# A change to a kernel

A Trainium2 kernel in raw Bass. Each change is traced through the code before it is run; then its result is given, and at the end why.

## The inputs

The reference program's inputs, by name, type and shape:

~~~text
L0_attn_x: float32 [4, 1024, 1024]
L0_attn_wq_w: float32 [1024, 1024]
L0_attn_wq_b: float32 [1024]
L0_attn_wk_w: float32 [1024, 256]
L0_attn_wk_b: float32 [256]
L0_attn_wv_w: float32 [1024, 256]
L0_attn_wv_b: float32 [256]
L0_attn_wo_w: float32 [1024, 1024]
L0_attn_wo_b: float32 [1024]
L0_ffn_router_w: float32 [4, 1024]
L0_ffn_A: float32 [4, 16, 1024]
L0_ffn_B: float32 [4, 1024, 16]
L0_c: float32 [4, 1024]
L0_wmod: float32 [1024, 6144]
~~~

## The kernel

This version passes the check below. Parts that the changes do not touch are left out, as marked.

~~~python
from contextlib import ExitStack
import concourse.bass as bass
from concourse import mybir
ALU = mybir.AluOpType
ACT = mybir.ActivationFunctionType
F32 = mybir.dt.float32
F32R = mybir.dt.float32r
BF16 = mybir.dt.bfloat16
AX_X = mybir.AxisListType.X
P = 128
EPS = 1e-5
GATE_FLOOR = 0.25
def is_int(i, value):
    return isinstance(i, int) and i == value
def adaln_block(nc, x, w_q, w_k, w_v, w_o, b_q, b_k, b_v, b_o, lora_in, lora_out, c_t, w_mod, ident_in, earlier_in, out):
    NTOK, D = x.shape
    NB = c_t.shape[2]
    S = NTOK // NB
    KT = D // P
    NKV = w_k.shape[1]
    HD = 32
    REP = D // NKV
    G = NKV // HD
    E = 4
    R = lora_out.shape[0] // E
    BLK = 512
    NBLK = NTOK // BLK
    KVT = NKV // P
    assert S == 2 * BLK and REP * HD == P and KT == 8 and NBLK == 8 and G == 8
    NIT = NB * G
    q_hi_d = nc.dram_tensor("q_hi_d", (NIT, P, S), F32, kind="Internal").ap()
    q_lo_d = nc.dram_tensor("q_lo_d", (NIT, P, S), F32, kind="Internal").ap()
    k_hi_d = nc.dram_tensor("k_hi_d", (NIT * HD, S), F32, kind="Internal").ap()
    k_lo_d = nc.dram_tensor("k_lo_d", (NIT * HD, S), F32, kind="Internal").ap()
    v_d = nc.dram_tensor("v_d", (NIT, P, S // P, HD), F32, kind="Internal").ap()
    att_d = nc.dram_tensor("att_d", (NIT, P, S), F32, kind="Internal").ap()
    mod_raw_d = nc.dram_tensor("mod_raw_d", (4, NB, D), F32, kind="Internal").ap()
    mod_gate_d = nc.dram_tensor("mod_gate_d", (4, NB, D), F32, kind="Internal").ap()
    with ExitStack() as whole:
        def keep(name, shape, dt):
            return whole.enter_context(nc.sbuf_tensor(name, shape, dt))
        ident = keep("ident", [P, P], F32)
        project(nc, x, w_q, w_k, w_v, b_q, b_k, b_v, c_t, w_mod, ident_in, ident,
                q_hi_d, q_lo_d, k_hi_d, k_lo_d, v_d, mod_raw_d, mod_gate_d)
        wo_hi = keep("wo_hi", [P, KT, D], F32R)
        wo_lo = keep("wo_lo", [P, KT, D], F32R)
        attend(nc, w_o, ident, wo_hi, wo_lo, q_hi_d, q_lo_d, k_hi_d, k_lo_d, v_d, att_d)
        finish(nc, x, b_o, lora_in, lora_out, earlier_in, ident, wo_hi, wo_lo, att_d, mod_raw_d, mod_gate_d, out)
def project(nc, x, w_q, w_k, w_v, b_q, b_k, b_v, c_t, w_mod, ident_in, ident,
            q_hi_d, q_lo_d, k_hi_d, k_lo_d, v_d, mod_raw_d, mod_gate_d):
    NTOK, D = x.shape
    NB = c_t.shape[2]
    KT = D // P
    NKV = w_k.shape[1]
    KVT = NKV // P
    HD = 32
    G = NKV // HD
    NW = D + 2 * NKV
# ... lines 59 to 67 stand in the diff
    OBANKS = 4
# ... lines 69 to 82 stand in the diff
        return hf if is_int(i, -1) else kt % 2
    def w_count(ch):
        return 16 * MOD_CHUNKS // SLOTS + sum(16 if c < KT else 32 for c in range(ch + 1) if c % SLOTS == ch % SLOTS)
    def events(prepare, modulate):
        seen = []
# ... lines 88 to 93 stand in the diff
                seen += PREPARE.get(g, [])
        return seen
    def blocks(eng, do):
        do(0, 0, 0, events(True, True), 0)
        with eng.Fori(0, NBLK // 2 - 1) as n:
            do(n * 2 + 1, n, 1, events(True, False), None)
            do(n * 2 + 2, n + 1, 0, events(True, True), n + 1)
        do(NBLK - 1, NB - 1, 1, events(False, False), None)
    with ExitStack() as ctx:
        def sb(name, shape, dt):
            return ctx.enter_context(nc.sbuf_tensor(name, shape, dt))
        def sem(name):
            return ctx.enter_context(nc.semaphore(name))
        w_hi = sb("w_hi", [P, KT, NW], F32R)
        w_lo = sb("w_lo", [P, KT, NW], F32R)
        h_hi = sb("h_hi", [P, 2, KT, BLK], F32R)
        h_lo = sb("h_lo", [P, 2, KT, BLK], F32R)
        xn = sb("xn", [P, HT, D], F32)
        stage = sb("stage", [P, SLOTS, D], F32)
        h_f = sb("h_f", [P, 2, HALF], F32)
        side = sb("side", [P, 3 * BLK + 4 * HALF], F32)
        o_hi = sb("o_hi", [P, 2, BLK], F32R)
        o_lo = sb("o_lo", [P, 2, BLK], F32R)
        cs = sb("cs", [P, KT, NB], F32)
        ce = sb("ce", [P, KT, NB], F32)
        cr = sb("cr", [P, KT, NB], F32)
        c_rep = sb("c_rep", [P, KT, 32], F32)
# ... lines 121 to 138 stand in the diff
        w_hi_done = sem("w_hi_done")
        wq_lo_done = sem("wq_lo_done")
        wkv_lo_done = sem("wkv_lo_done")
        mod_step = sem("mod_step")
        c_exp = sem("c_exp")
        c_step = sem("c_step")
        c_done = sem("c_done")
        x_in = sem("x_in")
        x1_in = sem("x1_in")
        stats_done = sem("stats_done")
        std_done = sem("std_done")
        xn_ready = sem("xn_ready")
        waited = sem("waited")
        ln_step = sem("ln_step")
        turned = sem("turned")
        h_ready = sem("h_ready")
        h_hi_done = sem("h_hi_done")
        h_lo_done = sem("h_lo_done")
        o_ready = sem("o_ready")
        o_taken = sem("o_taken")
# ... lines 159 to 165 stand in the diff
        w_mod_t = w_mod.rearrange("(k p) n -> p k n", p=P)
        xn1 = side[:, BLK:BLK + HT * D].rearrange("p (t d) -> p t d", t=HT)
        def normed(i, hf):
            return xn1 if is_int(i, -1) and hf == 1 else xn
        with nc.Block() as block:
            @block.sync
            def _(sp):
                def fetch(half):
                    if not is_int(half, 0):
                        sp.wait_ge(turned, half * KT)
                    sp.dma_start(xn[:, :, :], x[bass.ds(half * HALF, HALF), :].rearrange("(t p) d -> p t d", p=P))\
                      .then_inc(x_in, 16)
                sp.dma_start(cs[:, :, :], c_t).then_inc(small_in, 16)
# ... lines 179 to 185 stand in the diff
                        sp.dma_start(xn1, x[HALF:2 * HALF, :].rearrange("(t p) d -> p t d", p=P))\
                          .then_inc(x1_in, 16)
                    if ch >= SLOTS:
                        sp.wait_ge(stage_used, ch - SLOTS + 1)
                    sp.dma_start(stage[:, ch % SLOTS, :], w_mod_t[:, ch // 2, (ch % 2) * D:(ch % 2 + 1) * D])\
                      .then_inc(stage_in[ch % SLOTS], 16)
                for ch in range(W_CHUNKS):
                    slot = ch % SLOTS
                    if ch == KT + SLOTS:
                        fetch(2)
                    if ch < SLOTS:
                        sp.wait_ge(stage_used, MOD_CHUNKS - SLOTS + ch + 1)
                    elif ch - SLOTS < KT:
                        sp.wait_ge(wq_lo_done, ch - SLOTS + 1)
                    else:
                        sp.wait_ge(wkv_lo_done, ch - SLOTS - KT + 1)
                    rows = slice((ch % KT) * P, (ch % KT + 1) * P)
                    if ch < KT:
                        sp.dma_start(stage[:, slot, :], w_q[rows, :]).then_inc(stage_in[slot], 16)
                    else:
                        sp.dma_start(stage[:, slot, 0:NKV], w_k[rows, :]).then_inc(stage_in[slot], 16)
                        sp.dma_start(stage[:, slot, NKV:2 * NKV], w_v[rows, :]).then_inc(stage_in[slot], 16)
                def do(i, b, par, evs, vec):
                    cols = slice(par * BLK, (par + 1) * BLK)
                    for ev in evs:
                        if ev == ("fetch", 0) and is_int(i, 0):
# ... lines 212 to 236 stand in the diff
                            sp.wait_ge(stage_used, vec * (2 * SLOTS) + (MOD_CHUNKS + ev[1] * SLOTS))
                            for s in range(SLOTS):
                                sp.dma_start(stage[:, s, :],
                                             w_mod_t[:, ev[1] * SLOTS + s, bass.ds(vec * D + 2 * D, D)])\
                                  .then_inc(stage_in[s], 16)
                        elif ev == ("mod", 1):
                            sp.wait_ge(row_ready, vec + 1)
                            for j in range(4):
                                src = slice(32 * j, 32 * j + 25, 8)
                                for d, t in ((mod_raw_d, mrow), (mod_gate_d, mgate)):
                                    dst = d.rearrange("v b n -> (v b) n")[bass.ds(vec * NB, NB),
                                                                          j * HALF:(j + 1) * HALF]
                                    sp.dma_start(dst, t[src, :]).then_inc(row_out, 16)
# ... lines 250 to 260 stand in the diff
                    act.wait_ge(stage_in[slot], w_count(ch))
                    cols = slice(0, D) if ch < KT else slice(D, NW)
                    nc.scalar.copy(w_hi[:, kt, cols], stage[:, slot, 0:cols.stop - cols.start])\
                      .then_inc(w_hi_done, 1)
                def do(i, b, par, evs, vec):
                    for ev in evs:
                        if ev[0] == "stats":
                            half = i * 2 + (2 + ev[1])
                            act.wait_ge(stats_done, half + 1)
                            nc.scalar.activation(std[:, :], mv[:, :, 1], ACT.Sqrt, bias=eps[:, 0:1])\
                              .then_inc(std_done, 1)
                        elif ev[0] == "w":
                            weights(ev[1])
                        elif ev[0] == "turn":
                            hf, kt = ev[1:]
                            tile = tile_at(i, hf, kt)
                            if kt == 0 and hf == 0 and not is_int(i, -1):
                                act.wait_ge(o_ready, i * NG)
# ... lines 279 to 289 stand in the diff
            def _(pool):
                def weights(ch):
                    slot, kt = ch % SLOTS, ch % KT
                    pool.wait_ge(w_hi_done, ch + 1)
                    nc.gpsimd.tensor_tensor(w_lo[:, kt, D:NW], stage[:, slot, 0:NW - D],
                                            w_hi[:, kt, D:NW].bitcast(F32),
                                            ALU.subtract).then_inc(wkv_lo_done, 1)
                def do(i, b, par, evs, vec):
                    for ev in evs:
                        if ev[0] == "turn":
                            hf, kt = ev[1:]
                            tile = tile_at(i, hf, kt)
                            cols = slice(hf * HALF, (hf + 1) * HALF)
                            pool.wait_ge(h_hi_done, tile + 1)
                            nc.gpsimd.tensor_tensor(h_lo[:, 1 - par, kt, cols], h_f[:, bank_at(i, hf, kt), :],
                                                    h_hi[:, 1 - par, kt, cols].bitcast(F32), ALU.subtract)\
# ... lines 306 to 314 stand in the diff
                do(-1, -1, 1, FIRST, None)
                blocks(pool, do)
            @block.vector
            def _(dve):
                nc.vector.memset(eps[:, :], EPS)
                dve.wait_ge(c_exp, 1)
                nc.vector.tensor_scalar(cr[:, :, :], ce[:, :, :], 1.0, None, ALU.add).then_inc(c_step, 1)
                dve.wait_ge(c_step, 1)
                nc.vector.reciprocal(ce[:, :, :], cr[:, :, :]).then_inc(c_step, 1)
                dve.wait_ge(c_step, 2)
                nc.vector.tensor_tensor(cr[:, :, :], cs[:, :, :], ce[:, :, :], ALU.mult).then_inc(c_step, 1)
                dve.wait_ge(c_step, 3)
                nc.vector.tensor_copy(c_rep[:, :, :].rearrange("p k (b r) -> p k b r", b=NB),
                                      cr[:, :, :].unsqueeze(3).broadcast_to([P, KT, NB, 8])).then_inc(c_done, 1)
                def do(i, b, par, evs, vec):
                    for ev in evs:
                        if ev[0] == "stats":
                            half = i * 2 + (2 + ev[1])
                            xs = normed(i, ev[1])
                            if not is_int(i, -1):
                                dve.wait_ge(x_in, half * 16)
                            else:
                                dve.wait_ge(x1_in if ev[1] else x_in, 16)
                            for t in range(HT):
                                for c in range(2):
                                    last = nc.vector.bn_stats(stats[:, t, c, :], xs[:, t, c * 512:(c + 1) * 512])
# ... lines 341 to 343 left out
                            for t in range(HT):
                                last = nc.vector.bn_aggr(mv[:, t, :], stats[:, t, :, :].rearrange("p c s -> p (c s)"))
                            last.then_inc(stats_done, 1)
                        elif ev[0] == "norm":
# ... lines 348 to 356 left out
                        elif ev[0] == "shift":
                            dve.wait_ge(stage_used, MOD_CHUNKS)
                            nc.vector.tensor_copy(o_f[:, 0, :], m_ps[:, :]).then_inc(mod_step, 1)
                            dve.wait_ge(mod_step, 2)
                            m = t_ps[:, 0, :].rearrange("p (c v j b r) -> p v j c b r", c=KT // 2, v=2, j=2, b=NB)
                            nc.vector.tensor_copy(shift[:, :, :].rearrange("p (j c) b -> p j c b", j=2),
                                                  m[:, 0, :, :, :, 0])
                            nc.vector.tensor_scalar(scale1[:, :, :].rearrange("p (j c) b -> p j c b", j=2),
                                                    m[:, 1, :, :, :, 0], 1.0, None, ALU.add).then_inc(mod_step, 1)
                            dve.wait_ge(mod_step, 3)
                        elif ev[0] == "w" and ev[1] < KT:
                            ch = ev[1]
                            dve.wait_ge(w_hi_done, ch + 1)
                            nc.vector.tensor_tensor(w_lo[:, ch, 0:D], stage[:, ch % SLOTS, :],
                                                    w_hi[:, ch, 0:D].bitcast(F32), ALU.subtract)\
                              .then_inc(wq_lo_done, 1)
                        elif ev[0] == "turn":
                            hf, kt = ev[1:]
                            tile = tile_at(i, hf, kt)
                            bank = bank_at(i, hf, kt)
                            dve.wait_ge(turned, tile + 1)
                            if not (is_int(i, -1) and kt == 0):
                                dve.wait_ge(h_lo_done, tile - 1)
                            at = b + par
                            nc.vector.tensor_scalar(h_f[:, bank, :], t_ps[:, bank, 0:HALF],
                                                    scale1[:, kt, bass.ds(at, 1)], shift[:, kt, bass.ds(at, 1)],
                                                    ALU.mult, ALU.add).then_inc(h_ready, 1)
                        elif ev[0] == "group":
# ... lines 385 to 400 stand in the diff
                            nc.vector.tensor_copy(mrow[:, :], m_ps[:, 0:HALF]).then_inc(row_step, 1)
                            dve.wait_ge(row_step, vec * 3 + 1)
                            nc.vector.tensor_scalar(mmax[:, :], mrow[:, :], GATE_FLOOR, None, ALU.max)
                            nc.vector.tensor_scalar(mmin[:, :], mrow[:, :], -GATE_FLOOR, None, ALU.min)\
                              .then_inc(row_step, 1)
                            dve.wait_ge(row_step, vec * 3 + 2)
                            nc.vector.scalar_tensor_tensor(mmax[:, :], mrow[:, :], 0.0, mmax[:, :], ALU.is_ge, ALU.mult)
                            nc.vector.scalar_tensor_tensor(mmin[:, :], mrow[:, :], 0.0, mmin[:, :], ALU.is_lt, ALU.mult)\
                              .then_inc(row_step, 1)
                            dve.wait_ge(row_step, vec * 3 + 3)
                            nc.vector.tensor_tensor(mgate[:, :], mmax[:, :], mmin[:, :], ALU.add).then_inc(row_ready, 1)
                do(-1, -1, 1, FIRST, None)
                blocks(dve, do)
            @block.tensor
            def _(pe):
                pe.wait_ge(c_done, 1)
                for kt in range(KT):
                    for v in range(2):
                        ch = 2 * kt + v
                        pe.wait_ge(stage_in[ch % SLOTS], 16 * (ch // SLOTS + 1))
                    for j in range(4):
                        last = nc.tensor.matmul(m_ps[32 * j:32 * j + 32, :], c_rep[:, kt, :],
# ... lines 423 to 425 left out
                def first_groups(kt):
                    pe.wait_ge(h_lo_done, 2 * kt + 2)
                    pe.wait_ge(wq_lo_done, kt + 1)
                    for g in range(OBANKS):
                        for n, (h, w) in enumerate(((h_hi, w_hi), (h_hi, w_lo), (h_lo, w_hi))):
                            last = nc.tensor.matmul(o_ps[:, g, :], w[:, kt, g * P:(g + 1) * P], h[:, 0, kt, :],
# ... lines 432 to 434 left out
                def do(i, b, par, evs, vec):
                    for ev in evs:
                        if ev[0] == "turn":
# ... lines 438 to 442 left out
                                pe.wait_ge(h_ready, tile - 1)
                            for t in range(HT):
                                last = nc.tensor.transpose(t_ps[:, bank_at(i, hf, kt), t * P:(t + 1) * P],
                                                           normed(i, hf)[:, t, kt * P:(kt + 1) * P], ident[:, :])
                            last.then_inc(turned, 1)
                        elif ev[0] == "shift":
                            pe.wait_ge(mod_step, 1)
                            for c in range(KT // 2):
                                last = nc.tensor.transpose(t_ps[:, 0, c * P:(c + 1) * P],
                                                           o_f[:, 0, c * P:(c + 1) * P], ident[:, :])
                            last.then_inc(mod_step, 1)
                            pe.wait_ge(mod_step, 3)
                        elif ev[0] == "w":
                            if 2 <= ev[1] <= KT + 1:
                                first_groups(ev[1] - 2)
                        elif ev[0] == "group" and is_int(i, 0) and ev[1] < OBANKS:
                            pass
                        elif ev[0] == "group":
                            g = ev[1]
                            if g == 0:
                                pe.wait_ge(h_lo_done, i * (2 * KT) + 2 * KT)
                            if is_int(i, 0) and g == QG:
# ... lines 465 to 482 stand in the diff
                                pe.wait_ge(row_ready, vec)
                            for s in range(SLOTS):
                                pe.wait_ge(stage_in[s], vec * 32 + (stage_base[s] + 16 * (part + 1)))
                                for j in range(4):
                                    last = nc.tensor.matmul(m_ps[32 * j:32 * j + 32, 0:HALF],
                                                            c_rep[:, part * SLOTS + s, :],
                                                            stage[:, s, j * HALF:(j + 1) * HALF],
                                                            start=(part == 0 and s == 0),
                                                            stop=(part == 1 and s == SLOTS - 1))
                                last.then_inc(stage_used, 1)
                stage_base = [w_count(W_CHUNKS - SLOTS + slot) for slot in range(SLOTS)]
                do(-1, -1, 1, FIRST, None)
                blocks(pe, do)
def attend(nc, w_o, ident, wo_hi, wo_lo, q_hi_d, q_lo_d, k_hi_d, k_lo_d, v_d, att_d):
    NIT, _, S = q_hi_d.shape
    HD = 32
    REP = P // HD
    KT = w_o.shape[0] // P
    D = w_o.shape[1]
    SCALE = float(HD) ** -0.5
    QW = 512
    NQW = S // QW
# ... lines 505 to 509 left out
    STACK = 3 * HD
# ... lines 511 to 522 left out
    START_STEPS = [3, 3, 3, 3, 3, 3, 2, 2]
# ... lines 524 to 526 left out
    def beside(pair, slot, s):
        if is_int(pair, 0):
            at = sum(START_STEPS[:s])
            part = START_PLAN[at:at + START_STEPS[s]]
# ... lines 531 to 534 left out
    with ExitStack() as ctx:
        def sb(name, shape, dt):
            return ctx.enter_context(nc.sbuf_tensor(name, shape, dt))
        def ps(name, shape):
            return ctx.enter_context(nc.psum_tensor(name, shape, F32))
        def sem(name):
            return ctx.enter_context(nc.semaphore(name))
        q_st = sb("q_st", [ROWS, QR, HEADS, S], F32R)
        k_st = sb("k_st", [ROWS, 2, S], F32R)
        v_sb = sb("v_sb", [P, 2, NKT, HD], F32)
        p_t = sb("p_t", [P, NKT, REP, QW], F32)
        p_sum = sb("p_sum", [P, 2, REP, QW], F32)
        ones = sb("ones", [P, HD], F32)
# ... lines 548 to 591 left out
        with nc.Block() as block:
            @block.sync
            def _(sp):
                def load_q(pair, slot):
                    for row, src in ((0, q_hi_d), (1, q_lo_d), (2, q_hi_d)):
                        sp.dma_start(q_st[row * HD:(row + 1) * HD, slot, :, :].bitcast(F32),
                                     src.rearrange("i (j d) s -> (i j) d s", d=HD)[bass.ds(pair * HEADS, HEADS)]
                                     .rearrange("j d s -> d j s")).then_inc(q_in[slot], 16)
                def load_k(it, u):
                    for row, src in ((0, k_hi_d), (1, k_hi_d), (2, k_lo_d)):
                        sp.dma_start(k_st[row * HD:(row + 1) * HD, u, :].bitcast(F32), src[bass.ds(it * HD, HD), :])\
                          .then_inc(k_in[u], 16)
                def load_v(it, u):
                    sp.dma_start(v_sb[:, u, :, :], v_d.rearrange("i p t c -> (i p) t c")[bass.ds(it * P, P)])\
# ... lines 606 to 612 left out
                def store(pair, par):
                    sp.wait_ge(a_ready, pair + 1)
                    for h in range(NQW):
                        sp.dma_start(att_d.rearrange("i p s -> (i p) s")[bass.ds(pair * (HEADS * HD), HEADS * HD),
                                                                         h * QW:(h + 1) * QW],
                                     a_sb[h * HEADS * HD:(h + 1) * HEADS * HD, par, :]).then_inc(a_out[par], 16)
# ... lines 619 to 621 left out
                for part in range(2):
                    ks = slice(part * KT // 2, (part + 1) * KT // 2)
                    sp.dma_start(p_t[:, ks, 0:D // QW, :],
# ... lines 625 to 649 left out
            def _(pool):
                nc.gpsimd.memset(ones[:, :], 1.0).then_inc(consts, 1)
                for k in range(KT):
                    pool.wait_ge(wo_hi_done, k + 1)
                    nc.gpsimd.tensor_tensor(wo_lo[:, k, :], p_t[:, k, 0:D // QW, :].rearrange("p j n -> p (j n)"),
                                            wo_hi[:, k, :].bitcast(F32), ALU.subtract).then_inc(wo_lo_done, 1)
                def do(pair, slot, it):
                    total = p_sum[:, slot % 2, :, :]
                    for kt in range(1, SUMMED):
# ... lines 659 to 666 left out
                        nc.gpsimd.tensor_tensor(total, before, p_t[:, kt, :, :], ALU.add).then_inc(sum_done, 1)
                pairs(pool, do)
            @block.scalar
            def _(act):
                for k in range(KT):
                    act.wait_ge(wo_in[k // (KT // 2)], 16)
                    nc.scalar.copy(wo_hi[:, k, :], p_t[:, k, 0:D // QW, :].rearrange("p j n -> p (j n)"))\
# ... lines 674 to 679 left out
                def take_num(pair):
# ... lines 681 to 683 left out
                    nc.scalar.copy(num_sb[:, :], num_ps[:, :]).then_inc(num_taken, 1)
# ... lines 685 to 706 left out
            def _(dve):
# ... lines 708 to 720 left out
                def divide(pair, par, piece):
# ... lines 722 to 725 left out
                    elif piece == 1:
                        dve.wait_ge(den_taken, pair + 1)
                        nc.vector.reciprocal(rden_c[:, :], den_t[:, :, 0]).then_inc(rden_step, 1)
                    elif piece == 2:
# ... lines 730 to 734 left out
                    else:
                        dve.wait_ge(rden_step, pair * 2 + 2)
                        dve.wait_ge(num_taken, pair + 1)
                        if not below(pair, 2):
                            dve.wait_ge(a_out[par], (pair - par) * (8 * NQW))
                        nc.vector.tensor_tensor(a_sb[:, par, :], den_ps[:, :], num_sb[:, :], ALU.mult)\
# ... lines 741 to 762 left out
            def _(pe):
# ... lines 764 to 778 left out
                def turn_max(pair, slot):
# ... lines 780 to 782 left out
                    elif not is_int(pair, 0):
                        pe.wait_ge(den_taken, pair - 1)
                    nc.tensor.matmul(m_ps, mx[:, slot % 2, :], ident[:, :], start=True, stop=True)\
# ... lines 786 to 795 left out
                def add_num(pair, slot, s):
# ... lines 797 to 802 left out
                    for c in range(REP):
                        last = nc.tensor.matmul(num_ps[c * HD:(c + 1) * HD, :], v_sb[:, slot // 2, s, :],
                                                p_t[:, s, c, :], start=s == 0, stop=s == NKT - 1)
                    last.then_inc(num_done, 1)
                def add_den(pair, s):
# ... lines 808 to 812 left out
                    for c in range(REP):
                        last = nc.tensor.matmul(den_ps[c * HD:(c + 1) * HD, :], ones[:, :], p_t[:, s, c, :],
                                                start=s == SUMMED, stop=False)
                    last.then_inc(den_done, 1)
                def add_sum(pair, par):
                    pe.wait_ge(sum_done, pair * SUMS + SUMS)
                    for c in range(REP):
                        last = nc.tensor.matmul(den_ps[c * HD:(c + 1) * HD, :], ones[:, :], p_sum[:, par, c, :],
# ... lines 821 to 855 left out
def finish(nc, x, b_o, lora_in, lora_out, earlier_in, ident, wo_hi, wo_lo, att_d, mod_raw_d, mod_gate_d, out):
    NTOK, D = x.shape
    KT = D // P
    NB = mod_raw_d.shape[1]
    G = att_d.shape[0] // NB
    E = 4
# ... lines 862 to 864 left out
    NT = NTOK // P
    TPB = NT // NB
    HW = 512
    XR = 4
    with ExitStack() as ctx:
        def sb(name, shape, dt):
            return ctx.enter_context(nc.sbuf_tensor(name, shape, dt))
        def ps(name, shape):
            return ctx.enter_context(nc.psum_tensor(name, shape, F32))
        def sem(name):
            return ctx.enter_context(nc.semaphore(name))
        ga = sb("ga", [P, NB, D], F32)
        up_w = sb("up_w", [2 * ER, D], F32)
        up_hi = sb("up_hi", [2 * ER, NB, D], F32R)
        up_lo = sb("up_lo", [2 * ER, NB, D], F32R)
        up_f = sb("up_f", [2 * ER, D], F32)
# ... lines 881 to 885 left out
        bo = sb("bo", [P, D], F32)
# ... lines 887 to 890 left out
        x_sb = sb("x_sb", [P, 4, D], F32)
        x1 = sb("x1", [P, XR, D], F32)
        xn = sb("xn2", [P, D], F32)
        h_t = sb("h_t", [P, 2, KT, P], F32)
        stats = sb("stats2", [P, 2, 6], F32)
# ... lines 896 to 911 left out
        o_ps = ps("o2_ps", [P, 2, D])
        t_ps = ps("t2_ps", [P, D])
# ... lines 914 to 930 left out
        o_taken = sem("o2_taken")
# ... lines 932 to 951 left out
        def slots(eng, do):
# ... lines 953 to 957 left out
            for t in range(LAG):
                do(NT + t, NB, t)
        LAG = 4
        def tile_of(slot, b, t, lag):
            if isinstance(slot, int) and not 0 <= slot - lag < NT:
                return None
            return slot - lag, (b if t >= lag else b - 1), (t - lag) % TPB
        def batch(table, b):
            return table[:, bass.ds(b, 1), :].rearrange("p b n -> p (b n)")
        with nc.Block() as block:
            @block.sync
            def _(sp):
                for u in range(XR):
                    sp.sem_inc(y_out[u], 16)
                def tables(slot):
                    if slot == 0:
                        sp.dma_start(bo[:, :], b_o[0, :].partition_broadcast(P)).then_inc(bo_in, 16)
                    if slot == 1:
# ... lines 976 to 978 left out
                        for b in range(NB):
                            sp.dma_start(ga[:, b, :], mod_gate_d[0, b, :].partition_broadcast(P)).then_inc(ga_in, 16)
                    if slot == 2:
# ... lines 982 to 985 left out
                        for b in range(NB):
                            sp.dma_start(up_hi[:, b, :].bitcast(F32), mod_gate_d[3, b, :].partition_broadcast(2 * ER))\
                              .then_inc(lora_loaded, 16)
                def do(slot, b, t):
                    now = tile_of(slot, b, t, 0)
                    if now:
# ... lines 992 to 995 left out
                        src = att_d.rearrange("i p s -> (i p) s")[bass.ds(b * (G * P), G * P), t * P:(t + 1) * P]
# ... lines 997 to 999 left out
                        sp.dma_start(x_sb[:, t % 4, :], x[bass.ds(T * P, P), :]).then_inc(x_in[t % 4], 16)
# ... lines 1001 to 1007 left out
                def store(old):
                    T, _, t = old
                    sp.wait_ge(y_ready, T * 2 + 2)
                    sp.dma_start(out[bass.ds(T * P, P), :], x1[:, t % XR, :]).then_inc(y_out[t % XR], 16)
                slots(sp, both)
                store((NT - 1, NB - 1, TPB - 1))
                for u in range(XR):
                    sp.wait_ge(y_out[u], 16 * NT // XR + 16)
# ... lines 1016 to 1044 left out
            def _(act):
                def do(slot, b, t):
                    now = tile_of(slot, b, t, 0)
                    if now:
# ... lines 1049 to 1053 left out
                        nc.scalar.copy(a_hi[:, u, :, :], a_f[:, u, :, :]).then_inc(a_hi_done, 1)
                    now = tile_of(slot, b, t, 2)
                    if now:
                        act.wait_ge(var_done, now[0] + 1)
                        nc.scalar.activation(std[:, :], mv[:, 1:2], ACT.Sqrt, bias=eps[:, 0:1]).then_inc(std_done, 1)
# ... lines 1059 to 1063 left out
                    if now:
# ... lines 1065 to 1067 left out
                        for kt in range(KT):
                            last = nc.scalar.activation(h_t[:, tt % 2, kt, :], t_ps[:, kt * P:(kt + 1) * P],
                                                        ACT.Identity, bias=batch(shift2, bb)[:, kt:kt + 1],
# ... lines 1071 to 1073 left out
                    if now:
# ... lines 1075 to 1078 left out
                        nc.scalar.copy(gmid_t[:, tt % 2, :], g_ps[:, MID_T])
                        nc.scalar.copy(gmid_f[ER:2 * ER, :], g_ps[ER:2 * ER, MID_T]).then_inc(gmid_taken, 1)
# ... lines 1081 to 1083 left out
            def _(dve):
# ... lines 1085 to 1088 left out
                nc.vector.tensor_scalar(scale2[:, :, :].rearrange("p b k -> p (b k)"), t_ps[:, P:P + NB * KT],
                                        1.0, None, ALU.add).then_inc(mod_ready, 1)
                dve.wait_ge(ga_in, 16 * NB)
                def do(slot, b, t):
                    now = tile_of(slot, b, t, 2)
                    if now:
# ... lines 1095 to 1099 left out
                        nc.vector.tensor_tensor(xs, o_ps[:, tt % 2, :], bo[:, :], ALU.add).then_inc(o_taken, 1)
                        dve.wait_ge(o_taken, T + 1)
# ... lines 1102 to 1104 left out
                        nc.vector.tensor_tensor(xs, xs, x_sb[:, tt % 4, :], ALU.add).then_inc(x1_ready, 1)
                        dve.wait_ge(x1_ready, T + 1)
                        for c in range(2):
                            last = nc.vector.bn_stats(stats[:, c, :], xs[:, c * HW:(c + 1) * HW])
# ... lines 1109 to 1111 left out
                        nc.vector.bn_aggr(mv[:, :], stats[:, :, :].rearrange("p c s -> p (c s)")).then_inc(var_done, 1)
# ... lines 1113 to 1120 left out
                    if late:
                        add(late, 1)
# ... lines 1123 to 1130 left out
                    if mids:
                        T = mids[0]
                        at = [0]
                        if is_int(T, 0):
                            dve.wait_ge(lora_loaded, LORA_LOADS)
                        def step(ins):
                            at[0] += 1
                            ins.then_inc(r_step, 1)
                            dve.wait_ge(r_step, T * STEPS + at[0])
# ... lines 1140 to 1143 left out
                        rows = logit.unsqueeze(2).broadcast_to([P, E, E])
                        cols = logit.unsqueeze(1).broadcast_to([P, E, E])
                        nc.vector.tensor_tensor(above[:, :, :], cols, rows, ALU.is_gt)
                        nc.vector.tensor_tensor(tied[:, :, :], cols, rows, ALU.is_equal)
# ... lines 1148 to 1150 left out
                        step(nc.vector.tensor_tensor(above[:, :, :], above[:, :, :], tied[:, :, :], ALU.add))
                        step(nc.vector.tensor_reduce(rank[:, :], above[:, :, :], AX_X, ALU.add))
                    now = tile_of(slot, b, t, 4)
                    if now:
                        add(now, 0)
                    if mids:
# ... lines 1157 to 1161 left out
                        assert at[0] == STEPS
# ... lines 1163 to 1169 left out
                def add(now, half):
# ... lines 1171 to 1173 left out
                    nc.vector.tensor_tensor(x1[:, tt % XR, cols], d_ps[:, :], x1[:, tt % XR, cols], ALU.add)\
                      .then_inc(y_ready, 1)
                slots(dve, do)
                add((NT - 1, NB - 1, TPB - 1), 1)
            @block.tensor
            def _(pe):
                def project_half(now, half):
# ... lines 1181 to 1183 left out
                    if half == 0:
                        pe.wait_ge(a_lo_done, T + 1)
                        if not (is_int(T, 0) or is_int(T, 1)):
                            pe.wait_ge(o_taken, T - 1)
                    for k in range(KT):
                        for n, (a, w) in enumerate(((a_hi, wo_hi), (a_hi, wo_lo), (a_lo, wo_hi))):
                            last = nc.tensor.matmul(o_ps[:, u, cols], a[:, u, k, :], w[:, k, cols],
# ... lines 1191 to 1208 left out
                def do(slot, b, t):
                    proj, turn, mids, add = (tile_of(slot, b, t, lag) for lag in (1, 2, 3, 4))
                    if proj:
                        project_half(proj, 0)
                        if is_int(proj[0], 0):
                            pe.wait_ge(mod_in, 32)
                            for v in range(2):
                                last = nc.tensor.transpose(t_ps[:, v * P:v * P + NB * KT], mod_rows[:, v, :],
                                                           ident[0:NB * KT, 0:NB * KT])
# ... lines 1218 to 1229 left out
                    if add:
                        experts_half(add, 0)
                    if proj:
                        project_half(proj, 1)
                    if turn:
                        T = turn[0]
# ... lines 1236 to 1240 left out
                        for k in range(KT):
                            last = nc.tensor.transpose(t_ps[:, k * P:(k + 1) * P], xn[:, k * P:(k + 1) * P], ident[:, :])
                        last.then_inc(turned, 1)
                    if mids:
# ... lines 1245 to 1247 left out
                        nc.tensor.transpose(g_ps[:, MID_T], gmid[:, :, :].rearrange("p n r -> p (n r)"), ident[:, :])\
                          .then_inc(gmid_turned, 1)
                    if add:
                        experts_half(add, 1)
                slots(pe, do)
def kernel(L0_attn_x, L0_attn_wq_w, L0_attn_wq_b, L0_attn_wk_w, L0_attn_wk_b, L0_attn_wv_w, L0_attn_wv_b,
# ... lines 1254 to 1266 left out
    arrays = {
# ... lines 1268 to 1272 left out
        "b_v": np.asarray(L0_attn_wv_b),
# ... lines 1274 to 1282 left out
    args = {n: nc.dram_tensor(n, a.shape, mybir.dt.from_np(a.dtype), kind="ExternalInput").ap()
            for n, a in arrays.items()}
    out = nc.dram_tensor("out", (bsz * s, d), F32, kind="ExternalOutput").ap()
# ... lines 1286 to 1288 left out
~~~

## The check

Each version is built for the chip and then run in the instruction-level simulator with its race detector on. The run must end, and the outputs must be finite and agree with the reference within bounds. A version can fail by a data race, a semaphore race, a deadlock, NaN or inf, wrong values, a read of memory that it has not written, or a refusal by the build. The simulator fills memory that was never written with NaN and refuses most reads of bytes that still belong to an earlier tile. The race detector takes semaphore waits and drains, with what follows from them, as order. Queue order serves between TensorE's matmuls and transposes, except in the row-tile case below; on another engine it does not order a compute instruction's write after an earlier compute instruction's read, whatever the distance. It also counts as data races, when nothing orders them, two engines on one PSUM bank and 32-partition quadrant, reads included; two matmuls from different row tiles of one tiling mode into one bank and quadrant; and two Pool instructions in which different Q7 cores both read or both write the same 16 partitions, the cores being counted from each operand's start partition. A wait on an engine's compute instruction covers its earlier compute instructions. Most reads of SBUF or PSUM bytes last written under another tensor's name are refused, padding included.

## Change 1, to the kernel above

~~~diff
--- before.py
+++ after.py
@@ -59,9 +59,10 @@
     BLK = 512
     HALF = 256
     HT = HALF // P
-    QG, KG, VG = KT, KVT, BLK // P
-    NG = QG + KG + VG
+    QG, VG, KG = KT, KVT, KVT
+    NG = QG + VG + KG
     QK = QG + KG
+    NT = BLK // P
     SLOTS = 4
     MOD_CHUNKS = 2 * KT
     W_CHUNKS = 2 * KT
@@ -69,14 +70,19 @@
     NBLK = NTOK // BLK
     PREPARE = {-1: [("fetch", 0)], 0: [("stats", 0)], 1: [("norm", 0)], 2: [("turn", 0, 0), ("turn", 0, 1)],
                3: [("turn", 0, 2), ("turn", 0, 3)], 4: [("turn", 0, 4), ("turn", 0, 5)],
-               5: [("turn", 0, 6), ("turn", 0, 7), ("fetch", 1)], 7: [("stats", 1)], 8: [("norm", 1)],
-               9: [("turn", 1, 0), ("turn", 1, 1)], 10: [("turn", 1, 2), ("turn", 1, 3)],
-               11: [("turn", 1, 4), ("turn", 1, 5)], 12: [("turn", 1, 6), ("turn", 1, 7)]}
+               5: [("turn", 0, 6), ("turn", 0, 7), ("fetch", 1)], 6: [("stats", 1)], 7: [("norm", 1)],
+               8: [("turn", 1, 0), ("turn", 1, 1)], 9: [("turn", 1, 2), ("turn", 1, 3)],
+               10: [("turn", 1, 4), ("turn", 1, 5)], 11: [("turn", 1, 6), ("turn", 1, 7)]}
+    VTURN = {QG + 1 + v: [("vturn", v)] for v in range(VG)}
     MODULATE = {-1: [("rows", 0)], 3: [("mod", 0), ("rows", 1)], 11: [("mod", 1)]}
     FIRST = [("stats", 0), ("norm", 0), ("stats", 1), ("norm", 1), ("shift",)]
     for kt in range(KT):
         FIRST += [("w", kt), ("turn", 0, kt), ("turn", 1, kt)]
     FIRST += [("w", KT + kt) for kt in range(KT)]
+    def kind(g):
+        return "q" if g < QG else ("v" if g < QG + VG else "k")
+    def split_index(g):
+        return g if g < QG else g - VG
     def tile_at(i, hf, kt):
         return 2 * kt + hf if is_int(i, -1) else i * (2 * KT) + ((2 + hf) * KT + kt)
     def bank_at(i, hf, kt):
@@ -88,6 +94,7 @@
         for g in range(-1, NG):
             if g >= 0:
                 seen.append(("group", g))
+            seen += VTURN.get(g, [])
             if modulate:
                 seen += MODULATE.get(g, [])
             if prepare:
@@ -121,18 +128,19 @@
         shift = sb("shift", [P, KT, NB], F32)
         scale1 = sb("scale1", [P, KT, NB], F32)
         bias_qk = sb("bias_qk", [P, QK], F32)
-        bias_v = sb("bias_v", [P, NKV], F32)
+        bias_v = sb("bias_v", [P, VG], F32)
         stats = sb("stats", [P, HT, 2, 6], F32)
         mv = sb("mv", [P, HT, 2], F32)
         std = sb("std", [P, HT], F32)
         rstd = sb("rstd", [P, HT], F32)
         eps = sb("eps", [P, 1], F32)
         o_f = side[:, 0:2 * BLK].rearrange("p (u s) -> p u s", u=2)
-        v_f = side[:, 2 * BLK:3 * BLK].rearrange("p (u n) -> p u n", u=2)
+        v_f = side[:, 2 * BLK:3 * BLK]
         mrow, mmax, mmin, mgate = (side[:, 3 * BLK + n * HALF:3 * BLK + (n + 1) * HALF] for n in range(4))
         t_ps = ctx.enter_context(nc.psum_tensor("t_ps", [P, 2, 512], F32))
         o_ps = ctx.enter_context(nc.psum_tensor("o_ps", [P, OBANKS, 512], F32))
         m_ps = ctx.enter_context(nc.psum_tensor("m_ps", [P, 512], F32))
+        v_ps = ctx.enter_context(nc.psum_tensor("v_ps", [P, 512], F32))
         small_in = sem("small_in")
         stage_in = [sem(f"stage_in{s}") for s in range(SLOTS)]
         stage_used = sem("stage_used")
@@ -159,7 +167,9 @@
         o_hi_done = sem("o_hi_done")
         o_lo_done = sem("o_lo_done")
         qk_out = [sem(f"qk_out{s}") for s in range(2)]
-        v_out = [sem(f"v_out{s}") for s in range(2)]
+        v_turned = sem("v_turned")
+        v_taken = sem("v_taken")
+        v_out = sem("v_out")
         row_ready = sem("row_ready")
         row_step = sem("row_step")
         row_out = sem("row_out")
@@ -179,7 +189,9 @@
                 sp.dma_start(ident[:, :], ident_in).then_inc(small_in, 16)
                 sp.dma_start(bias_qk[:, 0:QG], b_q).then_inc(small_in, 16)
                 sp.dma_start(bias_qk[:, QG:QK], b_k).then_inc(small_in, 16)
-                sp.dma_start(bias_v[:, :], b_v.partition_broadcast(P)).then_inc(small_in, 16)
+                for v in range(VG):
+                    sp.dma_start(bias_v[:, v:v + 1], b_v[v * P:(v + 1) * P].rearrange("(p o) -> p o", o=1))\
+                      .then_inc(small_in, 16)
                 for ch in range(MOD_CHUNKS):
                     if ch == SLOTS:
                         fetch(0)
@@ -212,25 +224,26 @@
                             pass
                         elif ev[0] == "fetch":
                             fetch(i * 2 + (2 + ev[1]))
-                        elif ev[0] == "group" and ev[1] < QK:
+                        elif ev[0] == "group" and kind(ev[1]) != "v":
                             g = ev[1]
+                            n = split_index(g)
                             if g < QG:
                                 dst_hi = q_hi_d.rearrange("i p s -> (i p) s")
                                 dst_lo = q_lo_d.rearrange("i p s -> (i p) s")
                                 rows = bass.ds(b * (G * P) + g * P, P)
                             else:
                                 dst_hi, dst_lo = k_hi_d, k_lo_d
-                                rows = bass.ds(b * (G * HD) + (g - QG) * P, P)
-                            sp.wait_ge(o_hi_done, i * QK + (g + 1))
+                                rows = bass.ds(b * (G * HD) + (g - QG - VG) * P, P)
+                            sp.wait_ge(o_hi_done, i * QK + (n + 1))
                             sp.dma_start(dst_hi[rows, cols], o_hi[:, g % 2, :].bitcast(F32)).then_inc(qk_out[g % 2], 16)
-                            sp.wait_ge(o_lo_done, i * QK + (g + 1))
+                            sp.wait_ge(o_lo_done, i * QK + (n + 1))
                             sp.dma_start(dst_lo[rows, cols], o_lo[:, g % 2, :].bitcast(F32)).then_inc(qk_out[g % 2], 16)
-                        elif ev[0] == "group":
-                            v = ev[1] - QK
-                            sp.wait_ge(o_taken, i * NG + (ev[1] + 1))
-                            dst = v_d.rearrange("i p t c -> t p i c")[par * VG + v][:, bass.ds(b * G, G), :]
-                            sp.dma_start(dst, v_f[:, v % 2, :].rearrange("p (i c) -> p i c", c=HD))\
-                              .then_inc(v_out[v % 2], 16)
+                        elif ev[0] == "vturn":
+                            v = ev[1]
+                            sp.wait_ge(v_taken, i * VG + (v + 1))
+                            dst = v_d.rearrange("i p t c -> p i t c")[:, bass.ds(b * G + v * (P // HD), P // HD),
+                                                                     par * NT:(par + 1) * NT, :]
+                            sp.dma_start(dst, v_f.rearrange("p (i t c) -> p i t c", t=NT, c=HD)).then_inc(v_out, 16)
                         elif ev[0] == "rows":
                             if ev == ("rows", 0) and is_int(vec, 0):
                                 sp.wait_ge(wkv_lo_done, KT)
@@ -250,11 +263,11 @@
                 blocks(sp, do)
                 for s in range(2):
                     sp.wait_ge(qk_out[s], 32 * NBLK * QK // 2)
-                    sp.wait_ge(v_out[s], 16 * NBLK * VG // 2)
+                sp.wait_ge(v_out, 16 * NBLK * VG)
                 sp.wait_ge(row_out, 16 * 8 * NB)
             @block.scalar
             def _(act):
-                act.wait_ge(small_in, 80)
+                act.wait_ge(small_in, 64 + 16 * VG)
                 nc.scalar.activation(ce[:, :, :], cs[:, :, :], ACT.Exp, scale=-1.0).then_inc(c_exp, 1)
                 def weights(ch):
                     slot, kt = ch % SLOTS, ch % KT
@@ -279,11 +292,17 @@
                             act.wait_ge(h_ready, tile + 1)
                             nc.scalar.copy(h_hi[:, 1 - par, kt, hf * HALF:(hf + 1) * HALF], h_f[:, bank_at(i, hf, kt), :])\
                               .then_inc(h_hi_done, 1)
-                        elif ev[0] == "group" and ev[1] < QK:
+                        elif ev[0] == "group" and kind(ev[1]) != "v":
                             g = ev[1]
                             act.wait_ge(o_taken, i * NG + (g + 1))
-                            act.wait_ge(qk_out[g % 2], i * (32 * QK // 2) + 32 * (g // 2))
+                            act.wait_ge(qk_out[g % 2], i * (32 * QK // 2) + 32 * (split_index(g) // 2))
                             nc.scalar.copy(o_hi[:, g % 2, :], o_f[:, g % 2, :]).then_inc(o_hi_done, 1)
+                        elif ev[0] == "vturn":
+                            v = ev[1]
+                            act.wait_ge(v_turned, i * VG + (v + 1))
+                            act.wait_ge(v_out, i * (16 * VG) + 16 * v)
+                            nc.scalar.copy(v_f.rearrange("p (i t c) -> p t i c", t=NT, c=HD),
+                                           v_ps[:, :].rearrange("p (t i c) -> p t i c", t=NT, c=HD)).then_inc(v_taken, 1)
                 do(-1, -1, 1, FIRST, None)
                 blocks(act, do)
             @block.gpsimd
@@ -306,9 +325,9 @@
                               .then_inc(h_lo_done, 1)
                         elif ev[0] == "w" and ev[1] >= KT:
                             weights(ev[1])
-                        elif ev[0] == "group" and ev[1] < QK:
+                        elif ev[0] == "group" and kind(ev[1]) != "v":
                             g = ev[1]
-                            pool.wait_ge(o_hi_done, i * QK + (g + 1))
+                            pool.wait_ge(o_hi_done, i * QK + (split_index(g) + 1))
                             nc.gpsimd.tensor_tensor(o_lo[:, g % 2, :], o_f[:, g % 2, :],
                                                     o_hi[:, g % 2, :].bitcast(F32), ALU.subtract)\
                               .then_inc(o_lo_done, 1)
@@ -385,16 +404,14 @@
                             g = ev[1]
                             dve.wait_ge(o_ready, i * NG + (g + 1))
                             bank = (par * NG + g) % OBANKS
-                            if g < QK:
-                                if not (is_int(i, 0) and g < 2):
-                                    dve.wait_ge(o_lo_done, i * QK + (g - 1))
-                                nc.vector.tensor_scalar(o_f[:, g % 2, :], o_ps[:, bank, :], bias_qk[:, g:g + 1],
-                                                        None, ALU.add).then_inc(o_taken, 1)
-                            else:
-                                v = g - QK
-                                dve.wait_ge(v_out[v % 2], i * (16 * VG // 2) + 16 * (v // 2))
-                                nc.vector.tensor_tensor(v_f[:, v % 2, :], o_ps[:, bank, 0:NKV], bias_v[:, :],
-                                                        ALU.add).then_inc(o_taken, 1)
+                            if kind(g - 2) == "v":
+                                dve.wait_ge(v_turned, i * VG + (g - 2 - QG + 1))
+                            elif not (is_int(i, 0) and g < 2):
+                                dve.wait_ge(o_lo_done, i * QK + (split_index(g) - 1))
+                            bias = bias_v[:, g - QG:g - QG + 1] if kind(g) == "v" else \
+                                bias_qk[:, split_index(g):split_index(g) + 1]
+                            nc.vector.tensor_scalar(o_f[:, g % 2, :], o_ps[:, bank, :], bias, None, ALU.add)\
+                              .then_inc(o_taken, 1)
                         elif ev == ("mod", 1):
                             dve.wait_ge(stage_used, vec * (2 * SLOTS) + (MOD_CHUNKS + 2 * SLOTS))
                             dve.wait_ge(row_out, vec * (16 * 8))
@@ -465,18 +482,22 @@
                                 pe.wait_ge(wkv_lo_done, KT)
                             pe.wait_ge(o_taken, i * NG + (g - OBANKS + 1))
                             bank = (par * NG + g) % OBANKS
+                            at = {"q": g, "v": g + KG, "k": g - VG}[kind(g)] * P
                             for kt in range(KT):
                                 for n, (h, w) in enumerate(((h_hi, w_hi), (h_hi, w_lo), (h_lo, w_hi))):
                                     begin, end = kt == 0 and n == 0, kt == KT - 1 and n == 2
-                                    if g < QK:
-                                        last = nc.tensor.matmul(o_ps[:, bank, :], w[:, kt, g * P:(g + 1) * P],
-                                                                h[:, par, kt, :], start=begin, stop=end)
-                                    else:
-                                        v = g - QK
-                                        last = nc.tensor.matmul(o_ps[:, bank, 0:NKV],
-                                                                h[:, par, kt, v * P:(v + 1) * P],
-                                                                w[:, kt, D + NKV:NW], start=begin, stop=end)
+                                    last = nc.tensor.matmul(o_ps[:, bank, :], w[:, kt, at:at + P],
+                                                            h[:, par, kt, :], start=begin, stop=end)
                             last.then_inc(o_ready, 1)
+                        elif ev[0] == "vturn":
+                            v = ev[1]
+                            pe.wait_ge(o_taken, i * NG + (QG + v + 1))
+                            if not (is_int(i, 0) and v == 0):
+                                pe.wait_ge(v_taken, i * VG + v)
+                            for t in range(NT):
+                                last = nc.tensor.transpose(v_ps[:, t * P:(t + 1) * P],
+                                                           o_f[:, (QG + v) % 2, t * P:(t + 1) * P], ident[:, :])
+                            last.then_inc(v_turned, 1)
                         elif ev[0] == "mod":
                             part = ev[1]
                             if part == 0 and not (is_int(vec, 0)):
~~~

### Trace

1. The diff, in order.
 - Constants: `QG, VG, KG = KT, KVT, KVT`, so 8, 2, 2. NG is 12 (was 14), QK is 10, `NT` is 4. Groups are now q 0–7, v 8–9, k 10–11.
 - Tables: `PREPARE` entries from `stats 1` on move one group earlier. `VTURN` is new. `kind` and `split_index` are new.
 - Buffers: `bias_v` is [P, 2]. `v_f` is one 512-wide buffer. `v_ps` is a new PSUM bank. `v_turned`, `v_taken` and a single `v_out` are new semaphores.
 - Sync: two `bias_v` loads, renumbered q/k stores, a v store per `vturn`, new final waits.
 - Scalar: `small_in` wait of 96, `split_index` in the `qk_out` wait, a copy `v_ps` to `v_f`.
 - Pool: `split_index` in the `o_hi_done` wait.
 - Vector: one `tensor_scalar` for all groups, with a new guard on `o_f`.
 - Tensor: v is projected like q and k, then four transposes into `v_ps`.

2. Space and banks. `t_ps` takes 2 banks, `o_ps` 4, `m_ps` 1 and `v_ps` 1, which makes 8 of 8. SBUF shrinks, since `bias_v` goes from 1024 to 8 bytes per partition. `bank = (par * NG + g) % OBANKS` with NG = 12 is g % 4. The wait `o_taken >= i * NG + (g - OBANKS + 1)` covers the group four earlier, which is the bank's last user. This closes.

3. Loads. `small_in` receives c_t, ident, b_q, b_k and two v pieces: 6 × 16 = 96 = `64 + 16 * VG`. Column v of `bias_v` gets channels 128v to 128v + 127, one per partition, which fits the new layout of v channels on partitions.

4. Weight columns. For v, `g + KG` gives 10 and 11, so columns 1280 to 1535, which is D + NKV to NW. For k, `g - VG` gives 8 and 9, so columns 1024 to 1279. Both are right.

5. v layout. `o_f` holds 128 channels (4 heads × 32) by 512 tokens. Transpose t leaves tokens on partitions and channels in `v_ps[:, t * P:(t + 1) * P]`, so (t i c) is the right reading. The copy writes (i t c). The store addresses heads `b * G + v * 4` onward and token tiles `par * 4` to `par * 4 + 3`. Shapes are [128, 4, 4, 32] on both sides. The operands are legal: the transpose lands in PSUM, and ScalarE reads PSUM as fp32.

6. `v_f` and `v_ps` reuse. The scalar copy waits `v_out >= i * 32 + 16 * v`, that is, every earlier v store, and only one store is in flight. PE waits `v_taken >= i * 2 + v` before overwriting `v_ps`. In the first block `v_f` lies over `xn1`. PE's reads of `xn1` precede its `v_turned` increment, and the copy waits for that. This closes.

7. Is there a cycle around `vturn`? PE runs group 9, vturn 0 (needs `o_taken` of group 8), group 10, vturn 1 (needs `o_taken` of group 9 and `v_taken` 1), group 11. Vector at group 10 waits `v_turned >= i * 2 + 1`, and at group 11 `i * 2 + 2`. Scalar does vturn 0 before group 10. Each wait points backward, so no cycle appears.

8. Store and copy counts. Scalar at g = 10 waits `qk_out[0] >= i * 160 + 32 * (8 // 2)`, which is the four even q groups of this block. Pool and Sync at g = 10 wait for counts of 9. The final `v_out` is 16 × 8 × 2 = 256. All agree.

9. The guard on `o_f`. Vector writes `o_f[:, g % 2, :]`, whose earlier readers are those of group g - 2. The old wait was `o_lo_done, i * QK + (g - 1)`, where count g - 1 means group g - 2 is finished. The new form is `o_lo_done, i * QK + (split_index(g) - 1)`, unless `kind(g - 2) == "v"`.
 - g = 2: count 1, group 0 finished. Right.
 - g = 7: count 6, group 5 finished. Right.
 - g = 8: `kind(6)` is "q", so this branch is taken. `split_index(8)` is 8 - 2 = 6, so the count is 5: only groups 0–4 are finished. The needed group is 6, count 7.
 - g = 9: `split_index` is 7, the count is 6, groups 0–5. The needed group is 7, count 8.
 - g = 10 and 11: `v_turned`, right.
 - g = 0 in a later block: count 10i - 1, where group 10 of the previous block is its ninth split. Right.

 So `split_index`, meant for q and k, falls short by two for the v groups.

10. Does another path order Vector's write of group 8 into `o_f[:, 0, :]` after Pool's read for group 6 (`nc.gpsimd.tensor_tensor(o_lo[:, g % 2, :], o_f[:, g % 2, :], ...)`)?
 - Vector's group 7 wait brings Pool only as far as group 5.
 - `o_ready` for group 8 comes from PE, which at group 8 waits only for `o_taken` of group 4, from Vector itself.
 - In blocks with preparation, `std_done` for `stats 1` follows Scalar's group 6 copy, so Scalar's read may be covered. Pool's read begins after that copy, on `o_hi_done`, so it is not.
 - `h_lo_done` waits before group 8 stem from turns at groups 2 to 5, which Pool runs before its group 6. `x_in` for fetch 1 is issued after Sync's group 5.
 - The norm lines are left out, but the last block runs `events(False, False)`, with no stats, norm, turn or mod. There, at i = 7, the only waits before the write are `o_ready >= 93` and `o_lo_done >= 75`. Pool's group 6 needs 77, and Scalar's group 6 copy is not waited for either.

 Nothing orders the write after the read.

11. Could distance in time hide it? A long matmul group lies between, so Pool has probably finished and the values may be right. The detector counts order from semaphore waits, though, not time. The Trainium skill says engines are unsynchronized and ordered only through semaphores. The pair is two engines on the same SBUF bytes, one writing. Group 9 against Pool's group 7 read has the same gap.

12. Remaining place: the shifted `PREPARE`. The last turns now fall after group 11, still inside the block, and PE's group 0 waits `h_lo_done >= i * 16 + 16`. Nothing new arises there.

13. Weighing. Layout, counts, banks and progress all close. The fault in step 9 is present in every block on every schedule: `o_f` is rewritten at groups 8 and 9 with a wait two counts short. The forecast is a data race on `o_f` between Vector's write and Pool's read (in the last block Scalar's as well). Values would probably survive, and the race is what is met first.

Verdict before the run: it fails with a data race (chance of passing: 4 in 100).

### Result

The version failed with a data race.

~~~text
RaceCondition: Single-core race (core 0)
WRITE(side) without proper synchronization with prior op READ(side) which is Pool instruction #44, but this WRITE is only synchronized with Pool instructions through #41.
Prior Instruction I-1269 :  PL TensorTensor wait:S[o_hi_done]>=7 out=[dt.float32r@o_lo_set:[[1024, 128], [1, 512]]] in=[dt.float32@side_set:[[2560, 128], [1, 512]], dt.float32@o_hi_set:[[1024, 128], [1, 512]]] op=AluOpType.subtract  update:S[o_lo_done]++1
Current Instruction I-1724 : DVE TensorScalarPtr wait:S[o_lo_done]>=5 out=[dt.float32@side_set:[[2560, 128], [1, 512]]] in=[dt.float32@o_ps_set:[[2048, 128], [1, 512]], dt.float32@bias_v_set:[[2, 128], [1, 1]]] op0=AluOpType.add reverse0=False op1=AluOpType.bypass reverse1=False apply_transpose=False is_tensor_scalar_addr=False is_scalar_tensor_tensor=False is_tensor_tensor_scan=False negate_second_output=False  update:S[o_taken]++1
~~~

## Trying a fix

Step 9 found this: Vector's group 8 write of `o_f` waits `o_lo_done` >= 5, while Pool #44, the group 6 read behind `o_hi_done` >= 7, needs 7. Group 7's wait for 6 reaches only #41. Count `g - 1` serves every group in that branch, group 9 included.

~~~diff
--- before.py
+++ after.py
@@ -408,5 +408,5 @@
                                 dve.wait_ge(v_turned, i * VG + (g - 2 - QG + 1))
                             elif not (is_int(i, 0) and g < 2):
-                                dve.wait_ge(o_lo_done, i * QK + (split_index(g) - 1))
+                                dve.wait_ge(o_lo_done, i * QK + (g - 1))
                             bias = bias_v[:, g - QG:g - QG + 1] if kind(g) == "v" else \
                                 bias_qk[:, split_index(g):split_index(g) + 1]
~~~

Groups 8 and 9 now wait for Pool's groups 6 and 7, and Scalar's reads precede those through `o_hi_done`. Groups 0 to 7 keep their counts; 10 and 11 keep `v_turned`. The awaited Pool work depends only on earlier groups, so no cycle appears. The remaining risk is a fault hidden behind this early stop, such as in the left-out norm lines after the moved `PREPARE`; the other printed counts close. Chance of passing: 88 in 100.

The patched version passed the check.

The run confirms the count `g - 1` in the simulator; the patched version was not run on a chip. The patch cures the fault, adding only the missing order: Vector's groups 8 and 9 can no longer rewrite `o_f` while Pool still reads groups 6 and 7. It gives up only that unsafe overlap and no part of the change. No other printed place needs the correction.

## Why change 1 failed

The rule that decides the case, from the Trainium skill's overview, is that engines run in parallel and synchronize only through semaphores. A buffer that other engines read may be rewritten only when waits, with what follows from them, put its last readers first. Before the change, v groups came last in the block, went to `v_f` and never entered `o_f`, so the group number and the place in the `o_lo_done` count agreed for every group that used the guard.

A chip has the same unordered write after read; a late Pool would subtract from the wrong group's data. Whether timing ever exposes it is not run.

The trace in hindsight. Step 9 decided it, and step 10 closed the other paths for the last block. Its last-block numbers recount as 7 × 12 + 9 = 93, 70 + 5 = 75 and 77.

Two statements in step 10 are too strong. At group 8 of the first block PE waits not only for `o_taken` but also for `wkv_lo_done, KT`; Pool reaches that count in `FIRST`, before its group 6. In the last block the two named waits are not "the only waits before the write": group 7 has already waited for 76, which still covers only Pool's group 5. The step's conclusion stands.

Step 10 turned to the last block because the norm lines are left out. The message's `o_lo_done` wait puts the reported pair in the first block, i = 0.

The gap at group 9 is reported by no run; the patched version closes it with a wait for 8.

To carry over. When a change inserts groups that skip a counter into a numbered sequence over alternating buffers, compute each reuse wait from the group that last held the buffer, that is, from the counter that its last reader raises and that group's place in the count, and check it at the first groups past each boundary.
